# A change to a kernel

A Trainium2 kernel in raw Bass. Each change is traced through the code before it is run; then its result is given, and at the end why.

## The kernel

This version passes the check below.

~~~python
from contextlib import ExitStack
import concourse.bass as bass
from concourse import mybir
F32 = mybir.dt.float32
I32 = mybir.dt.int32
U32 = mybir.dt.uint32
ALU = mybir.AluOpType
ACT = mybir.ActivationFunctionType
AX_X = mybir.AxisListType.X
P = 128
EPS = 1e-5
def gnn_kernel(nc, x, src, dst, ea, We, be, W1, b1, W2, b2, gamma, beta, out):
    N, F = x.shape
    E, D = ea.shape
    WINDOWS = -(-N // P)
    TAIL = N - (WINDOWS - 1) * P
    G = 5
    SUPER = G * P
    SUPERS = E // SUPER
    RING = 5
    TURNS = SUPERS // RING
    ROWS = SUPERS // RING
    assert E % (SUPER * RING) == 0 and ROWS <= P and 4 * D == P and F * G <= 512
    FD = F + 1
    GROUP = 4
    GROUPS = -(-WINDOWS // GROUP)
    GN = GROUP * P
    LAST = WINDOWS - (GROUPS - 1) * GROUP
    BN = 500
    assert N % BN == 0 and GROUPS % 2 == 1
    xb_dram = nc.dram_tensor("xb_scratch", (WINDOWS * P, F), F32, kind="Internal").ap()
    g_dram = [nc.dram_tensor(f"g{h}_scratch", (WINDOWS * P, F), F32, kind="Internal").ap() for h in range(2)]
    span_dram = nc.dram_tensor("span_scratch", (SUPERS * 2,), I32, kind="Internal").ap()
    with ExitStack() as ctx:
        def sb(name, shape, dt=F32):
            return ctx.enter_context(nc.sbuf_tensor(name, shape, dt))
        def sem(name):
            return ctx.enter_context(nc.semaphore(name))
        bank = [ctx.enter_context(nc.psum_tensor(f"bank{i}", [P, 512], F32)) for i in range(8)]
        eaT_ps, seg_ps = bank[0], bank[3]
        emb_ps = [bank[1], bank[2]]
        ident = sb("ident", [P, P])
        node_i = sb("node_i", [P, P], I32)
        node = sb("node", [P, P])
        base_i = sb("base_i", [P, WINDOWS], I32)
        base = sb("base", [P, WINDOWS])
        eps = sb("eps", [P, 1])
        wide = sb("wide", [P, 4 * RING * SUPER])
        raw = {n: wide[0:ROWS, i * RING * SUPER:(i + 1) * RING * SUPER].bitcast(I32) for i, n in enumerate(("src", "dst"))}
        flt = {n: wide[0:ROWS, (2 + i) * RING * SUPER:(3 + i) * RING * SUPER] for i, n in enumerate(("src", "dst"))}
        h2T = wide[0:F, 0:WINDOWS * P]
        src_all = sb("src_all", [P, (SUPERS + RING) * G], U32)
        dst_all = sb("dst_all", [P, SUPERS * G])
        span_f = sb("span_f", [ROWS, RING, 2])
        span_n = sb("span_n", [ROWS, RING, 2], I32)
        span_w = sb("span_w", [ROWS, RING, 2], I32)
        span = sb("span", [1, SUPERS * 2], I32)
        xs = sb("xs", [P, WINDOWS * F])
        agg = sb("agg", [P, WINDOWS * FD])
        dis = sb("dis", [P, WINDOWS])
        inv = sb("inv", [P, WINDOWS])
        deg = sb("deg", [P, WINDOWS])
        root = sb("root", [P, WINDOWS])
        be_all = sb("be_all", [P, F])
        We4 = sb("We4", [P, 4 * F])
        W1_sb = sb("W1_sb", [F, F])
        W2_sb = sb("W2_sb", [F, F])
        cols = sb("cols", [F, 4])
        idx = sb("idx", [P, RING * G], U32)
        rows = sb("rows", [P, RING, G * F])
        ea_sb = sb("ea_sb", [P, RING, G * D])
        eaT = sb("eaT", [P, 2 * P])
        msg = sb("msg", [P, G * FD])
        hot = sb("hot", [P, SUPER])
        hs = sb("hs", [P, GROUP, F])
        yT = sb("yT", [F, GN])
        hT = sb("hT", [F, GN])
        hid = sb("hid", [F, GN])
        stats = sb("stats", [F, N // BN, 6])
        mv = sb("mv", [F, 2])
        bn = sb("bn", [F, 4])
        bnt = sb("bnt", [F, 1])
        lst = sb("lst", [P, GROUP, 6])
        lmv = sb("lmv", [P, GROUP, 2])
        lroot = sb("lroot", [P, GROUP])
        lrs = sb("lrs", [P, GROUP])
        agg3 = agg[:, :].rearrange("p (w f) -> p w f", f=FD)
        xs3 = xs[:, :].rearrange("p (w f) -> p w f", f=F)
        msg3 = msg[:, :].rearrange("p (g f) -> p g f", f=FD)
        hot3 = hot[:, :].rearrange("p (g n) -> p g n", n=P)
        stats2 = stats[:, :, :].rearrange("p n s -> p (n s)")
        s_raw = sem("s_raw")
        s_x = sem("s_x")
        s_w = sem("s_w")
        s_wz = sem("s_wz")
        s_xz = sem("s_xz")
        s_iota = sem("s_iota")
        s_const = sem("s_const")
        s_constf = sem("s_constf")
        s_flt = sem("s_flt")
        s_span = sem("s_span")
        s_spand = sem("s_spand")
        s_xb = sem("s_xb")
        s_tab = sem("s_tab")
        s_zero = sem("s_zero")
        idx_turned = sem("idx_turned")
        idx_taken = sem("idx_taken")
        held = sem("held")
        gathered = [sem(f"gathered{s}") for s in range(RING)]
        rows_free = sem("rows_free")
        ea_in = [sem(f"ea_in{s}") for s in range(RING)]
        ea_turned = sem("ea_turned")
        eaT_taken = sem("eaT_taken")
        embedded = sem("embedded")
        relu_done = sem("relu_done")
        hot_ready = sem("hot_ready")
        seg_done = sem("seg_done")
        acc_done = sem("acc_done")
        m_h = sem("m_h")
        m_T = sem("m_T")
        m_Tc = sem("m_Tc")
        m_1 = sem("m_1")
        m_1a = sem("m_1a")
        m_2 = sem("m_2")
        m_2a = sem("m_2a")
        m_st = sem("m_st")
        s_bn = sem("s_bn")
        s_bna = sem("s_bna")
        s_deg = sem("s_deg")
        s_dega = sem("s_dega")
        b_a = sem("b_a")
        b_T = sem("b_T")
        b_y = sem("b_y")
        ln = sem("ln")
        ln_v = sem("ln_v")
        ln_r = sem("ln_r")
        s_g = sem("s_g")
        s_res = sem("s_res")
        s_out = sem("s_out")
        block = ctx.enter_context(nc.Block())
        def hold(eng, semaphore, value):
            eng.wait_ge(semaphore, value)
            eng.sem_inc(held, 1)
        def nodes(t):
            return t.rearrange("(w p) f -> p w f", p=P)
        @block.sync
        def _(sp):
            for n, t in (("src", src), ("dst", dst)):
                sp.dma_start(raw[n], t.rearrange("(r e) -> r e", r=ROWS)).then_inc(s_raw, 16)
            sp.wait_ge(s_xz, 1)
            sp.dma_start(xs3[:, 0:WINDOWS - 1, :], nodes(x[0:N - TAIL, :])).then_inc(s_x, 16)
            sp.dma_start(xs3[0:TAIL, WINDOWS - 1, :], x[N - TAIL:N, :]).then_inc(s_x, 16)
            sp.dma_start(be_all[:, :], be.rearrange("(a f) -> a f", a=1).to_broadcast([P, F])).then_inc(s_x, 16)
            sp.wait_ge(s_wz, 1)
            for j in range(4):
                sp.dma_start(We4[j * D:(j + 1) * D, j * F:(j + 1) * F], We).then_inc(s_w, 16)
            sp.dma_start(W1_sb[:, :], W1).then_inc(s_w, 16)
            sp.dma_start(W2_sb[:, :], W2).then_inc(s_w, 16)
            for j, t in enumerate((b1, b2, gamma, beta)):
                sp.dma_start(cols[:, j:j + 1], t.rearrange("(f a) -> f a", a=1)).then_inc(s_w, 16)
            sp.wait_ge(s_span, 5)
            sp.dma_start(span_dram.rearrange("(r s) -> r s", r=ROWS),
                         span_w[:, :, :].rearrange("r k s -> r (k s)")).then_inc(s_spand, 16)
            sp.wait_ge(s_spand, 16)
            sp.dma_start(span[:, :], span_dram.rearrange("(a s) -> a s", a=1)).then_inc(s_spand, 16)
            sp.wait_ge(s_xb, 1)
            sp.dma_start(nodes(xb_dram), agg3[:, :, 0:F]).then_inc(s_tab, 16)
            ea_v = ea.rearrange("(k p g) d -> k p (g d)", p=P, g=G)
            with sp.Fori(0, TURNS) as t:
                for s in range(RING):
                    sp.wait_ge(ea_turned, t * RING + s + 1)
                    sp.dma_start(ea_sb[:, s, :], ea_v[bass.ds(t * RING + s, 1), :, :].rearrange("k p e -> (k p) e")
                                 ).then_inc(ea_in[s], 16)
            for h in range(2):
                sp.wait_ge(s_g, h + 1)
                sp.dma_start(nodes(g_dram[h]), agg3[:, :, 0:F]).then_inc(s_tab, 16)
            sp.wait_ge(s_res, GROUPS)
            sp.dma_start(nodes(out[0:N - TAIL, :]), xs3[:, 0:WINDOWS - 1, :]).then_inc(s_out, 16)
            sp.dma_start(out[N - TAIL:N, :], xs3[0:TAIL, WINDOWS - 1, :]).then_inc(s_out, 16)
            sp.wait_ge(s_out, 32)
        @block.gpsimd
        def _(pool):
            nc.gpsimd.memset(xs3[:, WINDOWS - 1, :], 0.0).then_inc(s_xz, 1)
            nc.gpsimd.memset(We4[:, :], 0.0).then_inc(s_wz, 1)
            nc.gpsimd.memset(ident[:, :], 0.0).then_inc(s_iota, 1)
            nc.gpsimd.memset(eps[:, :], EPS).then_inc(s_const, 1)
            nc.gpsimd.iota(node_i[:, :], pattern=[[1, P]], base=0, channel_multiplier=0).then_inc(s_const, 1)
            nc.gpsimd.iota(base_i[:, :], pattern=[[P, WINDOWS]], base=0, channel_multiplier=0).then_inc(s_const, 1)
            pool.wait_ge(s_iota, 1)
            nc.gpsimd.affine_select(out=ident[:, :], in_=ident[:, :], compare_op=ALU.not_equal, fill=1.0, base=0,
                                    pattern=[[-1, P]], channel_multiplier=1).then_inc(s_const, 1)
            pool.wait_ge(idx_taken, 2 * RING * G + 2)
            for p in range(3):
                table = [xb_dram, *g_dram][p]
                pool.wait_ge(s_tab, 16 * (p + 1))
                with pool.Fori(0, TURNS) as t:
                    for s in range(RING):
                        hold(pool, rows_free, t * RING + (p * SUPERS + s + 1))
                        for g in range(G):
                            pool.indirect_dma_start(
                                rows[:, s, g * F:(g + 1) * F], None, table,
                                bass.IndirectOffsetOnAxis(ap=idx[:, s * G + g:s * G + g + 1], axis=0),
                            ).then_inc(gathered[s], 16)
        def visits(eng, t, s):
            lo = eng.value_load(span[0:1, bass.ds(t * (2 * RING) + 2 * s, 1)], min_val=0, max_val=WINDOWS - 1)
            hi = eng.value_load(span[0:1, bass.ds(t * (2 * RING) + (2 * s + 1), 1)], min_val=0, max_val=WINDOWS - 1)
            return lo, hi + 1
        @block.tensor
        def _(pe):
            pe.wait_ge(s_const, 4)
            pe.wait_ge(s_flt, 2)
            for b in range(RING):
                for g in range(G):
                    if b:
                        pe.wait_ge(idx_taken, 2 * ((b - 1) * G + g + 1))
                    for i, n in enumerate(("src", "dst")):
                        v = flt[n][:, b * SUPER:(b + 1) * SUPER].rearrange("r (q g) -> r g q", g=G)[:, g, :]
                        nc.tensor.transpose(bank[g][:, i * P:i * P + ROWS], v, ident[0:ROWS, 0:ROWS]).then_inc(idx_turned, 1)
            seen = pe.alloc_register()
            pe.reg_mov(seen, 0)
            def segment(t, s, rhs, width):
                lo, hi = visits(pe, t, s)
                with pe.Fori(lo, hi):
                    n = pe.snap(seen)
                    pe.wait_ge(hot_ready, n + 1)
                    pe.wait_ge(acc_done, n + 1)
                    for g in range(G):
                        mm = nc.tensor.matmul(seg_ps[:, 0:width], hot3[:, g, :], rhs(g), start=(g == 0), stop=(g == G - 1))
                    mm.then_inc(seg_done, 1)
                    pe.reg_add(seen, seen, 1)
            def embed(t, s):
                k = t * RING + s
                pe.wait_ge(ea_in[s], t * 16 + 16)
                pe.wait_ge(eaT_taken, k + 1)
                nc.tensor.transpose(eaT_ps[:, 0:P], ea_sb[:, s, 0:P], ident[:, :])
                nc.tensor.transpose(eaT_ps[0:D, P:2 * P], ea_sb[:, s, P:P + D], ident[:, :]).then_inc(ea_turned, 1)
                pe.wait_ge(eaT_taken, k + 2)
                pe.wait_ge(rows_free, k + (RING if s == 0 else RING - 1))
                nc.tensor.matmul(emb_ps[s % 2][:, 0:4 * F], eaT[:, 0:P], We4[:, :], start=True, stop=True)
                nc.tensor.matmul(emb_ps[s % 2][:, 4 * F:5 * F], eaT[0:D, P:2 * P], We4[0:D, 0:F],
                                 start=True, stop=True).then_inc(embedded, 1)
            pe.wait_ge(s_w, 160)
            pe.wait_ge(s_spand, 32)
            pe.wait_ge(idx_taken, 2 * RING * G)
            embed(0, 0)
            def turn(t, last):
                for s in range(RING):
                    if s < RING - 1:
                        embed(t, s + 1)
                    elif not last:
                        embed(t + 1, 0)
                    pe.wait_ge(relu_done, t * RING + s + 1)
                    segment(t, s, lambda g: msg3[:, g, :], FD)
            with pe.Fori(0, TURNS - 1) as t:
                turn(t, False)
            turn(TURNS - 1, True)
            def mlp(j, nw):
                c = nw * P
                pe.wait_ge(m_h, j + 1)
                pe.wait_ge(m_Tc, j + 1)
                for i in range(nw):
                    tr = nc.tensor.transpose(bank[4][0:F, i * P:(i + 1) * P], hs[:, i, :], ident[:, :])
                tr.then_inc(m_T, 1)
                pe.wait_ge(m_Tc, j + 2)
                pe.wait_ge(m_1a, j + 1)
                nc.tensor.matmul(bank[5][0:F, 0:c], W1_sb[:, :], hT[:, 0:c], start=True, stop=True).then_inc(m_1, 1)
                pe.wait_ge(m_1a, j + 2)
                pe.wait_ge(m_2a, j + 1)
                nc.tensor.matmul(bank[6][0:F, 0:c], W2_sb[:, :], hid[:, 0:c], start=True, stop=True).then_inc(m_2, 1)
            with pe.Fori(0, GROUPS - 1) as j:
                mlp(j, GROUP)
            mlp(GROUPS - 1, LAST)
            def back(j, nw):
                pe.wait_ge(b_a, j + 1)
                pe.wait_ge(b_y, j + 1)
                for i in range(nw):
                    tr = nc.tensor.transpose(bank[4][:, i * F:(i + 1) * F], yT[:, i * P:(i + 1) * P], ident[0:F, 0:F])
                tr.then_inc(b_T, 1)
            with pe.Fori(0, GROUPS - 1) as j:
                back(j, GROUP)
            back(GROUPS - 1, LAST)
            for h in range(2):
                with pe.Fori(0, TURNS) as t:
                    for s in range(RING):
                        pe.wait_ge(gathered[s], t * (16 * G) + 16 * G * ((h + 1) * TURNS + 1))
                        segment(t, s, lambda g: rows[:, s, g * F:(g + 1) * F], F)
        @block.scalar
        def _(act):
            def take(t, s):
                k = t * RING + s
                act.wait_ge(embedded, k + 1)
                act.wait_ge(ea_turned, k + RING + 1)
                nc.scalar.copy(eaT[:, 0:P], eaT_ps[:, 0:P])
                nc.scalar.copy(eaT[0:D, P:2 * P], eaT_ps[0:D, P:2 * P]).then_inc(eaT_taken, 1)
            act.sem_inc(eaT_taken, 1)
            act.sem_inc(m_1a, 1)
            act.sem_inc(m_2a, 1)
            take(0, 0)
            def turn(t, last):
                for s in range(RING):
                    if s < RING - 1:
                        take(t, s + 1)
                    elif not last:
                        take(t + 1, 0)
                    act.wait_ge(rows_free, t * RING + (RING + s + 1))
                    nc.scalar.activation(msg3[:, :, 0:F], msg3[:, :, 0:F], ACT.Relu).then_inc(relu_done, 1)
            with act.Fori(0, TURNS - 1) as t:
                turn(t, False)
            turn(TURNS - 1, True)
            act.wait_ge(s_deg, 1)
            nc.scalar.activation(root[:, :], deg[:, :], ACT.Sqrt).then_inc(s_dega, 1)
            def mlp(j, nw):
                c = nw * P
                act.wait_ge(m_1, j + 2)
                act.wait_ge(m_2, j + 1)
                nc.scalar.activation(hid[:, 0:c], bank[5][0:F, 0:c], ACT.Relu, bias=cols[:, 0:1]).then_inc(m_1a, 1)
                act.wait_ge(m_2, j + 2)
                nc.scalar.activation(h2T[:, bass.ds(j * GN, c)], bank[6][0:F, 0:c], ACT.Identity, bias=cols[:, 1:2]).then_inc(m_2a, 1)
            act.sem_inc(m_2, 1)
            act.wait_ge(s_w, 160)
            with act.Fori(0, GROUPS - 1) as j:
                mlp(j, GROUP)
            mlp(GROUPS - 1, LAST)
            act.wait_ge(s_bn, 1)
            nc.scalar.activation(bn[:, 0:1], mv[:, 1:2], ACT.Sqrt, bias=eps[0:F, :]).then_inc(s_bna, 1)
            act.sem_inc(b_T, 1)
            act.wait_ge(s_bn, 5)
            def scale(j, nw):
                c = nw * P
                act.wait_ge(b_T, j + 1)
                nc.scalar.activation(yT[:, 0:c], h2T[:, bass.ds(j * GN, c)], ACT.Relu, bias=bn[:, 3:4], scale=bn[:, 2:3]).then_inc(b_a, 1)
            def ln_root(n):
                act.wait_ge(ln_v, n + 1)
                nc.scalar.activation(lroot[:, :], lmv[:, :, 1], ACT.Sqrt, bias=eps[:, :]).then_inc(ln_r, 1)
            with act.Fori(0, GROUPS - 1) as j:
                scale(j, GROUP)
                ln_root(j)
            scale(GROUPS - 1, LAST)
            ln_root(GROUPS - 1)
            with act.Fori(0, GROUPS) as j:
                ln_root(j + GROUPS)
        @block.vector
        def _(dve):
            dve.sem_inc(rows_free, RING)
            dve.sem_inc(ea_turned, RING)
            dve.sem_inc(embedded, 1)
            dve.sem_inc(acc_done, 1)
            dve.sem_inc(m_Tc, 1)
            dve.sem_inc(b_y, 1)
            nc.vector.memset(msg3[:, :, F:FD], 1.0).then_inc(s_constf, 1)
            nc.vector.memset(lmv[:, :, :], 1.0).then_inc(s_constf, 1)
            dve.wait_ge(s_raw, 32)
            for n in ("dst", "src"):
                nc.vector.tensor_copy(flt[n], raw[n]).then_inc(s_flt, 1)
            dve.wait_ge(s_flt, 1)
            d3 = flt["dst"].rearrange("r (k e) -> r k e", e=SUPER)
            nc.vector.tensor_reduce(span_f[:, :, 0], d3, AX_X, ALU.min).then_inc(s_span, 1)
            nc.vector.tensor_reduce(span_f[:, :, 1], d3, AX_X, ALU.max).then_inc(s_span, 1)
            dve.wait_ge(s_span, 2)
            nc.vector.tensor_scalar(span_f[:, :, :], span_f[:, :, :], float(N - 1), None, ALU.min).then_inc(s_span, 1)
            dve.wait_ge(s_span, 3)
            nc.vector.tensor_copy(span_n[:, :, :], span_f[:, :, :]).then_inc(s_span, 1)
            dve.wait_ge(s_span, 4)
            nc.vector.tensor_scalar(span_w[:, :, :], span_n[:, :, :], 7, None, ALU.arith_shift_right).then_inc(s_span, 1)
            dve.wait_ge(s_x, 48)
            nc.vector.tensor_tensor(agg3[:, :, 0:F], xs3, be_all[:, :].unsqueeze(1).to_broadcast([P, WINDOWS, F]),
                                    ALU.add).then_inc(s_xb, 1)
            dve.wait_ge(s_const, 4)
            nc.vector.tensor_copy(node[:, :], node_i[:, :]).then_inc(s_constf, 1)
            nc.vector.tensor_copy(base[:, :], base_i[:, :]).then_inc(s_constf, 1)
            srcv = src_all[:, 0:SUPERS * G].rearrange("q (r c) -> q c r", c=RING * G)
            dstv = dst_all[:, :].rearrange("q (r c) -> q c r", c=RING * G)
            for b in range(RING):
                for g in range(G):
                    for i, v in enumerate((srcv, dstv)):
                        dve.wait_ge(idx_turned, 2 * (b * G + g + 1))
                        nc.vector.tensor_copy(v[:, b * G + g, :],
                                              bank[g][:, i * P:i * P + ROWS]).then_inc(idx_taken, 1)
            dve.wait_ge(idx_taken, 2 * RING * G)
            for to in (idx[:, :], src_all[:, SUPERS * G:]):
                nc.vector.tensor_copy(to, src_all[:, 0:RING * G]).then_inc(idx_taken, 1)
            dve.wait_ge(s_tab, 16)
            nc.vector.memset(agg[:, :], 0.0).then_inc(s_zero, 1)
            dve.wait_ge(s_spand, 32)
            dve.wait_ge(s_constf, 4)
            dve.wait_ge(s_zero, 1)
            dve.wait_ge(idx_taken, 2 * RING * G + 2)
            def stage(t, s):
                nc.vector.tensor_copy(idx[:, s * G:(s + 1) * G], src_all[:, bass.ds(t * (RING * G) + (RING + s) * G, G)])
            seen = dve.alloc_register()
            dve.reg_mov(seen, 0)
            def accumulate(t, s, width):
                lo, hi = visits(dve, t, s)
                d = dst_all[:, bass.ds(t * (RING * G) + s * G, G)].unsqueeze(2).to_broadcast([P, G, P])
                with dve.Fori(lo, hi) as w:
                    n = dve.snap(seen)
                    nc.vector.scalar_tensor_tensor(out=hot3, in0=d, scalar=base[:, bass.ds(w, 1)],
                                                   in1=node[:, :].unsqueeze(1).to_broadcast([P, G, P]),
                                                   op0=ALU.subtract, op1=ALU.is_equal).then_inc(hot_ready, 1)
                    dve.wait_ge(seg_done, n + 1)
                    dve.wait_ge(acc_done, n + 1)
                    a = agg[:, bass.ds(w * FD, width)]
                    nc.vector.tensor_tensor(a, a, seg_ps[:, 0:width], ALU.add).then_inc(acc_done, 1)
                    dve.reg_add(seen, seen, 1)
            with dve.Fori(0, TURNS) as t:
                for s in range(RING):
                    dve.wait_ge(gathered[s], t * (16 * G) + 16 * G)
                    stage(t, s)
                    dve.wait_ge(embedded, t * RING + (s + 2))
                    nc.vector.tensor_tensor(msg3[:, :, 0:F], rows[:, s, :].rearrange("p (g f) -> p g f", f=F),
                                            emb_ps[s % 2][:, 0:G * F].rearrange("p (g f) -> p g f", f=F),
                                            ALU.add).then_inc(rows_free, 1)
                    accumulate(t, s, FD)
            n = dve.snap(seen)
            hold(dve, acc_done, n + 1)
            nc.vector.tensor_scalar(deg[:, :], agg3[:, :, F], 1.0, None, ALU.add).then_inc(s_deg, 1)
            dve.wait_ge(s_deg, 1)
            nc.vector.reciprocal(inv[:, :], deg[:, :]).then_inc(s_deg, 1)
            dve.wait_ge(s_dega, 1)
            nc.vector.reciprocal(dis[:, :], root[:, :]).then_inc(s_deg, 1)
            def mlp(j, nw):
                c = nw * P
                dve.wait_ge(m_T, j + 1)
                nc.vector.tensor_tensor(hs[:, 0:nw, :],
                                        agg[:, bass.ds(j * (GROUP * FD), nw * FD)].rearrange("p (w f) -> p w f", f=FD)[:, :, 0:F],
                                        xs[:, bass.ds(j * (GROUP * F), nw * F)].rearrange("p (w f) -> p w f", f=F),
                                        ALU.add).then_inc(m_h, 1)
                dve.wait_ge(m_T, j + 2)
                dve.wait_ge(m_1, j + 1)
                nc.vector.tensor_copy(hT[:, 0:c], bank[4][0:F, 0:c]).then_inc(m_Tc, 1)
            dve.sem_inc(m_1, 1)
            dve.sem_inc(m_T, 1)
            with dve.Fori(0, GROUPS - 1) as j:
                mlp(j, GROUP)
            mlp(GROUPS - 1, LAST)
            for c in range(N // BN):
                dve.wait_ge(m_2a, 1 + min(GROUPS, -(-(c + 1) * BN // GN)))
                nc.vector.bn_stats(stats[:, c, :], h2T[:, c * BN:(c + 1) * BN]).then_inc(m_st, 1)
            dve.wait_ge(m_st, N // BN)
            nc.vector.bn_aggr(mv[:, :], stats2).then_inc(s_bn, 1)
            dve.wait_ge(s_bna, 1)
            nc.vector.reciprocal(bn[:, 1:2], bn[:, 0:1]).then_inc(s_bn, 1)
            dve.wait_ge(s_bn, 2)
            nc.vector.tensor_tensor(bn[:, 2:3], bn[:, 1:2], cols[:, 2:3], ALU.mult).then_inc(s_bn, 1)
            dve.wait_ge(s_bn, 3)
            nc.vector.tensor_tensor(bnt[:, :], mv[:, 0:1], bn[:, 2:3], ALU.mult).then_inc(s_bn, 1)
            dve.wait_ge(s_bn, 4)
            nc.vector.tensor_tensor(bn[:, 3:4], cols[:, 3:4], bnt[:, :], ALU.subtract).then_inc(s_bn, 1)
            CH = 5
            def layer_norm(j, nw, m, done):
                w0 = j * GROUP
                xw = [xs[:, bass.ds((w0 + i) * F, F)] for i in range(nw)]
                hold(dve, ln, m * CH + 1)
                for i in range(nw):
                    st = nc.vector.bn_stats(lst[:, i, :], xw[i])
                st.then_inc(ln, 1)
                hold(dve, ln, m * CH + 2)
                for i in range(nw):
                    ag = nc.vector.bn_aggr(lmv[:, i, :], lst[:, i, :])
                ag.then_inc(ln_v, 1)
                dve.wait_ge(ln_r, m + 1)
                nc.vector.reciprocal(lrs[:, :], lroot[:, :]).then_inc(ln, 1)
                dve.wait_ge(ln, m * CH + 3)
                for i in range(nw):
                    ts = nc.vector.tensor_scalar(xw[i], xw[i], lmv[:, i, 0:1], lrs[:, i:i + 1], ALU.subtract, ALU.mult)
                ts.then_inc(ln, 1)
                if done is not None:
                    dve.wait_ge(ln, m * CH + 4)
            def first_norm(j, nw):
                w0 = j * GROUP
                xw = xs[:, bass.ds(w0 * F, nw * F)]
                dve.wait_ge(b_T, j + 2)
                nc.vector.tensor_tensor(xw, xw, bank[4][:, 0:nw * F], ALU.add).then_inc(b_y, 1)
                hold(dve, b_y, j + 2)
                layer_norm(j, nw, j, True)
                av = agg[:, bass.ds(w0 * FD, nw * FD)].rearrange("p (w f) -> p w f", f=FD)[:, :, 0:F]
                nc.vector.tensor_tensor(av, xw.rearrange("p (w f) -> p w f", f=F),
                                        dis[:, bass.ds(w0, nw)].unsqueeze(2).to_broadcast([P, nw, F]),
                                        ALU.mult).then_inc(ln, 2)
            dve.sem_inc(ln, 1)
            dve.wait_ge(s_deg, 3)
            with dve.Fori(0, GROUPS - 1) as j:
                first_norm(j, GROUP)
            first_norm(GROUPS - 1, LAST)
            dve.wait_ge(ln, GROUPS * CH + 1)
            dve.sem_inc(s_g, 1)
            for h in range(2):
                dve.wait_ge(s_tab, 16 * (h + 2))
                with dve.Fori(0, TURNS) as t:
                    for s in range(RING):
                        dve.wait_ge(gathered[s], t * (16 * G) + 16 * G * ((h + 1) * TURNS + 1))
                        stage(t, s)
                        accumulate(t, s, F)
                        dve.sem_inc(rows_free, 1)
                n = dve.snap(seen)
                hold(dve, acc_done, n + 1)
                if h == 0:
                    nc.vector.tensor_tensor(agg3[:, :, 0:F], agg3[:, :, 0:F],
                                            inv[:, :].unsqueeze(2).to_broadcast([P, WINDOWS, F]),
                                            ALU.mult).then_inc(s_g, 1)
                    dve.wait_ge(s_g, 2)
            def second_norm(j, nw):
                w0 = j * GROUP
                for i in range(nw):
                    xw = xs[:, bass.ds((w0 + i) * F, F)]
                    st = nc.vector.scalar_tensor_tensor(out=xw, in0=agg[:, bass.ds((w0 + i) * FD, F)],
                                                        scalar=dis[:, bass.ds(w0 + i, 1)], in1=xw,
                                                        op0=ALU.mult, op1=ALU.add)
                st.then_inc(b_y, 1)
                hold(dve, b_y, j + (GROUPS + 2))
                layer_norm(j, nw, j + GROUPS, True)
                dve.sem_inc(ln, 2)
                dve.sem_inc(s_res, 1)
            with dve.Fori(0, GROUPS - 1) as j:
                second_norm(j, GROUP)
            second_norm(GROUPS - 1, LAST)
_INS = ['x', 'src', 'dst', 'edge_attr_32', 'L0_gnn_We', 'L0_gnn_be', 'L0_gnn_W1', 'L0_gnn_b1',
        'L0_gnn_W2', 'L0_gnn_b2', 'L0_gnn_gamma', 'L0_gnn_beta']
_OUTS = [((12500, 96), 'float32')]
def kernel(**inputs):
    import numpy as _np
    import concourse.bacc as _bacc
    from concourse import mybir as _mybir
    from concourse.bass_utils import run_bass_kernel_spmd as _run
    nc = _bacc.Bacc("TRN2", target_bir_lowering=False, num_devices=1)
    arrays, args = {}, []
    for name in _INS:
        a = _np.ascontiguousarray(inputs[name])
        arrays[f"in_{name}_dram"] = a
        args.append(nc.dram_tensor(f"in_{name}_dram", a.shape, _mybir.dt.from_np(a.dtype), kind="ExternalInput").ap())
    for i, (shape, dtype) in enumerate(_OUTS):
        dt = _mybir.dt.from_np(_np.dtype(dtype))
        args.append(nc.dram_tensor(f"out_{i}_dram", shape, dt, kind="ExternalOutput").ap())
    gnn_kernel(nc, *args)
    r = _run(nc, [arrays], core_ids=[0])
    return r.results[0]["out_0_dram"]
~~~

## The check

Each version is built for the chip and then run in the instruction-level simulator with its race detector on. The run must end, and the outputs must be finite and agree with the reference within bounds. A version can fail by a data race, a semaphore race, a deadlock, NaN or inf, wrong values, a read of memory that it has not written, or a refusal by the build. The simulator fills memory that was never written with NaN and refuses most reads of bytes that still belong to an earlier tile.

## Change 1, to the kernel above

~~~diff
--- before.py
+++ after.py
@@ -30,14 +30,17 @@
     assert N % BN == 0 and GROUPS % 2 == 1
     xb_dram = nc.dram_tensor("xb_scratch", (WINDOWS * P, F), F32, kind="Internal").ap()
     g_dram = [nc.dram_tensor(f"g{h}_scratch", (WINDOWS * P, F), F32, kind="Internal").ap() for h in range(2)]
-    span_dram = nc.dram_tensor("span_scratch", (SUPERS * 2,), I32, kind="Internal").ap()
+    SPAN = 2 * RING + 2
+    assert SPAN % 4 == 0
+    span_dram = nc.dram_tensor("span_scratch", (TURNS, SPAN), I32, kind="Internal").ap()
     with ExitStack() as ctx:
         def sb(name, shape, dt=F32):
             return ctx.enter_context(nc.sbuf_tensor(name, shape, dt))
         def sem(name):
             return ctx.enter_context(nc.semaphore(name))
         bank = [ctx.enter_context(nc.psum_tensor(f"bank{i}", [P, 512], F32)) for i in range(8)]
-        eaT_ps, seg_ps = bank[0], bank[3]
+        eaT_ps = bank[0]
+        seg_ps = [bank[3], bank[4]]
         emb_ps = [bank[1], bank[2]]
         ident = sb("ident", [P, P])
         node_i = sb("node_i", [P, P], I32)
@@ -54,7 +57,7 @@
         span_f = sb("span_f", [ROWS, RING, 2])
         span_n = sb("span_n", [ROWS, RING, 2], I32)
         span_w = sb("span_w", [ROWS, RING, 2], I32)
-        span = sb("span", [1, SUPERS * 2], I32)
+        span = sb("span", [1, TURNS * SPAN], I32)
         xs = sb("xs", [P, WINDOWS * F])
         agg = sb("agg", [P, WINDOWS * FD])
         dis = sb("dis", [P, WINDOWS])
@@ -70,8 +73,8 @@
         rows = sb("rows", [P, RING, G * F])
         ea_sb = sb("ea_sb", [P, RING, G * D])
         eaT = sb("eaT", [P, 2 * P])
-        msg = sb("msg", [P, G * FD])
-        hot = sb("hot", [P, SUPER])
+        msg = sb("msg", [P, RING, G * FD])
+        hot = sb("hot", [P, RING, SUPER])
         hs = sb("hs", [P, GROUP, F])
         yT = sb("yT", [F, GN])
         hT = sb("hT", [F, GN])
@@ -86,8 +89,8 @@
         lrs = sb("lrs", [P, GROUP])
         agg3 = agg[:, :].rearrange("p (w f) -> p w f", f=FD)
         xs3 = xs[:, :].rearrange("p (w f) -> p w f", f=F)
-        msg3 = msg[:, :].rearrange("p (g f) -> p g f", f=FD)
-        hot3 = hot[:, :].rearrange("p (g n) -> p g n", n=P)
+        msg3 = [msg[:, s, :].rearrange("p (g f) -> p g f", f=FD) for s in range(RING)]
+        hot3 = [hot[:, s, :].rearrange("p (g n) -> p g n", n=P) for s in range(RING)]
         stats2 = stats[:, :, :].rearrange("p n s -> p (n s)")
         s_raw = sem("s_raw")
         s_x = sem("s_x")
@@ -116,6 +119,9 @@
         hot_ready = sem("hot_ready")
         seg_done = sem("seg_done")
         acc_done = sem("acc_done")
+        more_hot = sem("more_hot")
+        more_seg = sem("more_seg")
+        more_acc = sem("more_acc")
         m_h = sem("m_h")
         m_T = sem("m_T")
         m_Tc = sem("m_Tc")
@@ -159,10 +165,12 @@
             for j, t in enumerate((b1, b2, gamma, beta)):
                 sp.dma_start(cols[:, j:j + 1], t.rearrange("(f a) -> f a", a=1)).then_inc(s_w, 16)
             sp.wait_ge(s_span, 5)
-            sp.dma_start(span_dram.rearrange("(r s) -> r s", r=ROWS),
-                         span_w[:, :, :].rearrange("r k s -> r (k s)")).then_inc(s_spand, 16)
-            sp.wait_ge(s_spand, 16)
-            sp.dma_start(span[:, :], span_dram.rearrange("(a s) -> a s", a=1)).then_inc(s_spand, 16)
+            own = span_w[:, :, :].rearrange("r k s -> r (k s)")
+            sp.dma_start(span_dram[:, 0:2 * RING], own).then_inc(s_spand, 16)
+            sp.dma_start(span_dram[0:TURNS - 1, 2 * RING:SPAN], own[1:ROWS, 0:2]).then_inc(s_spand, 16)
+            sp.dma_start(span_dram[TURNS - 1:TURNS, 2 * RING:SPAN], own[0:1, 0:2]).then_inc(s_spand, 16)
+            sp.wait_ge(s_spand, 48)
+            sp.dma_start(span[:, :], span_dram.rearrange("(a r) s -> a (r s)", a=1)).then_inc(s_spand, 16)
             sp.wait_ge(s_xb, 1)
             sp.dma_start(nodes(xb_dram), agg3[:, :, 0:F]).then_inc(s_tab, 16)
             ea_v = ea.rearrange("(k p g) d -> k p (g d)", p=P, g=G)
@@ -201,10 +209,10 @@
                                 rows[:, s, g * F:(g + 1) * F], None, table,
                                 bass.IndirectOffsetOnAxis(ap=idx[:, s * G + g:s * G + g + 1], axis=0),
                             ).then_inc(gathered[s], 16)
-        def visits(eng, t, s):
-            lo = eng.value_load(span[0:1, bass.ds(t * (2 * RING) + 2 * s, 1)], min_val=0, max_val=WINDOWS - 1)
-            hi = eng.value_load(span[0:1, bass.ds(t * (2 * RING) + (2 * s + 1), 1)], min_val=0, max_val=WINDOWS - 1)
-            return lo, hi + 1
+        def spans(eng, t):
+            _, v = nc.values_load_multi_w_load_instructions(
+                span[0:1, bass.ds(t * SPAN, SPAN)], engines=[eng.engine], min_val=0, max_val=WINDOWS - 1)
+            return [(v[2 * i], v[2 * i + 1]) for i in range(RING + 1)]
         @block.tensor
         def _(pe):
             pe.wait_ge(s_const, 4)
@@ -216,18 +224,24 @@
                     for i, n in enumerate(("src", "dst")):
                         v = flt[n][:, b * SUPER:(b + 1) * SUPER].rearrange("r (q g) -> r g q", g=G)[:, g, :]
                         nc.tensor.transpose(bank[g][:, i * P:i * P + ROWS], v, ident[0:ROWS, 0:ROWS]).then_inc(idx_turned, 1)
-            seen = pe.alloc_register()
-            pe.reg_mov(seen, 0)
-            def segment(t, s, rhs, width):
-                lo, hi = visits(pe, t, s)
-                with pe.Fori(lo, hi):
-                    n = pe.snap(seen)
-                    pe.wait_ge(hot_ready, n + 1)
-                    pe.wait_ge(acc_done, n + 1)
+            pe_more = pe.alloc_register("pe_more")
+            pe.reg_mov(pe_more, 0)
+            def segment(k, s, span_s, rhs, width):
+                def products():
                     for g in range(G):
-                        mm = nc.tensor.matmul(seg_ps[:, 0:width], hot3[:, g, :], rhs(g), start=(g == 0), stop=(g == G - 1))
-                    mm.then_inc(seg_done, 1)
-                    pe.reg_add(seen, seen, 1)
+                        mm = nc.tensor.matmul(seg_ps[s % 2][:, 0:width], hot3[s][:, g, :], rhs(g),
+                                              start=(g == 0), stop=(g == G - 1))
+                    return mm
+                pe.wait_ge(hot_ready, k + 1)
+                pe.wait_ge(acc_done, k + (2 if s == 0 else 1))
+                products().then_inc(seg_done, 1)
+                first, last = span_s
+                with pe.If(last > first):
+                    with pe.Fori(first, last):
+                        pe.wait_ge(more_hot, pe.snap(pe_more) + 1)
+                        products().then_inc(more_seg, 1)
+                        pe.reg_add(pe_more, pe_more, 1)
+                        hold(pe, more_acc, pe.snap(pe_more) + 1)
             def embed(t, s):
                 k = t * RING + s
                 pe.wait_ge(ea_in[s], t * 16 + 16)
@@ -240,17 +254,18 @@
                 nc.tensor.matmul(emb_ps[s % 2][:, 4 * F:5 * F], eaT[0:D, P:2 * P], We4[0:D, 0:F],
                                  start=True, stop=True).then_inc(embedded, 1)
             pe.wait_ge(s_w, 160)
-            pe.wait_ge(s_spand, 32)
+            pe.wait_ge(s_spand, 64)
             pe.wait_ge(idx_taken, 2 * RING * G)
             embed(0, 0)
             def turn(t, last):
+                sp_t = spans(pe, t)
                 for s in range(RING):
                     if s < RING - 1:
                         embed(t, s + 1)
                     elif not last:
                         embed(t + 1, 0)
                     pe.wait_ge(relu_done, t * RING + s + 1)
-                    segment(t, s, lambda g: msg3[:, g, :], FD)
+                    segment(t * RING + s, s, sp_t[s], lambda g: msg3[s][:, g, :], FD)
             with pe.Fori(0, TURNS - 1) as t:
                 turn(t, False)
             turn(TURNS - 1, True)
@@ -281,9 +296,10 @@
             back(GROUPS - 1, LAST)
             for h in range(2):
                 with pe.Fori(0, TURNS) as t:
+                    sp_t = spans(pe, t)
                     for s in range(RING):
                         pe.wait_ge(gathered[s], t * (16 * G) + 16 * G * ((h + 1) * TURNS + 1))
-                        segment(t, s, lambda g: rows[:, s, g * F:(g + 1) * F], F)
+                        segment(t * RING + ((h + 1) * SUPERS + s), s, sp_t[s], lambda g: rows[:, s, g * F:(g + 1) * F], F)
         @block.scalar
         def _(act):
             def take(t, s):
@@ -303,7 +319,7 @@
                     elif not last:
                         take(t + 1, 0)
                     act.wait_ge(rows_free, t * RING + (RING + s + 1))
-                    nc.scalar.activation(msg3[:, :, 0:F], msg3[:, :, 0:F], ACT.Relu).then_inc(relu_done, 1)
+                    nc.scalar.activation(msg3[s][:, :, 0:F], msg3[s][:, :, 0:F], ACT.Relu).then_inc(relu_done, 1)
             with act.Fori(0, TURNS - 1) as t:
                 turn(t, False)
             turn(TURNS - 1, True)
@@ -344,10 +360,11 @@
             dve.sem_inc(rows_free, RING)
             dve.sem_inc(ea_turned, RING)
             dve.sem_inc(embedded, 1)
-            dve.sem_inc(acc_done, 1)
+            dve.sem_inc(acc_done, 2)
+            dve.sem_inc(more_acc, 1)
             dve.sem_inc(m_Tc, 1)
             dve.sem_inc(b_y, 1)
-            nc.vector.memset(msg3[:, :, F:FD], 1.0).then_inc(s_constf, 1)
+            nc.vector.memset(msg[:, :, :], 1.0).then_inc(s_constf, 1)
             nc.vector.memset(lmv[:, :, :], 1.0).then_inc(s_constf, 1)
             dve.wait_ge(s_raw, 32)
             for n in ("dst", "src"):
@@ -381,38 +398,56 @@
                 nc.vector.tensor_copy(to, src_all[:, 0:RING * G]).then_inc(idx_taken, 1)
             dve.wait_ge(s_tab, 16)
             nc.vector.memset(agg[:, :], 0.0).then_inc(s_zero, 1)
-            dve.wait_ge(s_spand, 32)
+            dve.wait_ge(s_spand, 64)
             dve.wait_ge(s_constf, 4)
             dve.wait_ge(s_zero, 1)
             dve.wait_ge(idx_taken, 2 * RING * G + 2)
             def stage(t, s):
                 nc.vector.tensor_copy(idx[:, s * G:(s + 1) * G], src_all[:, bass.ds(t * (RING * G) + (RING + s) * G, G)])
-            seen = dve.alloc_register()
-            dve.reg_mov(seen, 0)
-            def accumulate(t, s, width):
-                lo, hi = visits(dve, t, s)
+            dve_more = dve.alloc_register("dve_more")
+            dve.reg_mov(dve_more, 0)
+            def one_hot(t, s, w):
                 d = dst_all[:, bass.ds(t * (RING * G) + s * G, G)].unsqueeze(2).to_broadcast([P, G, P])
-                with dve.Fori(lo, hi) as w:
-                    n = dve.snap(seen)
-                    nc.vector.scalar_tensor_tensor(out=hot3, in0=d, scalar=base[:, bass.ds(w, 1)],
-                                                   in1=node[:, :].unsqueeze(1).to_broadcast([P, G, P]),
-                                                   op0=ALU.subtract, op1=ALU.is_equal).then_inc(hot_ready, 1)
-                    dve.wait_ge(seg_done, n + 1)
-                    dve.wait_ge(acc_done, n + 1)
+                return nc.vector.scalar_tensor_tensor(
+                    out=hot3[s], in0=d, scalar=base[:, bass.ds(w, 1)],
+                    in1=node[:, :].unsqueeze(1).to_broadcast([P, G, P]), op0=ALU.subtract, op1=ALU.is_equal)
+            def accumulate(k, t, s, span_s, width):
+                def add(w):
                     a = agg[:, bass.ds(w * FD, width)]
-                    nc.vector.tensor_tensor(a, a, seg_ps[:, 0:width], ALU.add).then_inc(acc_done, 1)
-                    dve.reg_add(seen, seen, 1)
-            with dve.Fori(0, TURNS) as t:
+                    return nc.vector.tensor_tensor(a, a, seg_ps[s % 2][:, 0:width], ALU.add)
+                first, last = span_s
+                dve.wait_ge(seg_done, k + 1)
+                dve.wait_ge(acc_done, k + 2)
+                add(first).then_inc(acc_done, 1)
+                with dve.If(last > first):
+                    with dve.Fori(first, last) as w:
+                        n = dve.snap(dve_more)
+                        one_hot(t, s, w + 1).then_inc(more_hot, 1)
+                        dve.wait_ge(more_seg, n + 1)
+                        add(w + 1).then_inc(more_acc, 1)
+                        dve.reg_add(dve_more, dve_more, 1)
+                        hold(dve, more_acc, n + 2)
+            def combine(t, s):
+                dve.wait_ge(gathered[s], t * (16 * G) + 16 * G)
+                stage(t, s)
+                dve.wait_ge(embedded, t * RING + (s + 2))
+                nc.vector.tensor_tensor(msg3[s][:, :, 0:F], rows[:, s, :].rearrange("p (g f) -> p g f", f=F),
+                                        emb_ps[s % 2][:, 0:G * F].rearrange("p (g f) -> p g f", f=F),
+                                        ALU.add).then_inc(rows_free, 1)
+            one_hot(0, 0, spans(dve, 0)[0][0]).then_inc(hot_ready, 1)
+            combine(0, 0)
+            def turn(t, last):
+                sp_t = spans(dve, t)
                 for s in range(RING):
-                    dve.wait_ge(gathered[s], t * (16 * G) + 16 * G)
-                    stage(t, s)
-                    dve.wait_ge(embedded, t * RING + (s + 2))
-                    nc.vector.tensor_tensor(msg3[:, :, 0:F], rows[:, s, :].rearrange("p (g f) -> p g f", f=F),
-                                            emb_ps[s % 2][:, 0:G * F].rearrange("p (g f) -> p g f", f=F),
-                                            ALU.add).then_inc(rows_free, 1)
-                    accumulate(t, s, FD)
-            n = dve.snap(seen)
-            hold(dve, acc_done, n + 1)
+                    if s < RING - 1 or not last:
+                        tn, sn = (t, s + 1) if s < RING - 1 else (t + 1, 0)
+                        one_hot(tn, sn, sp_t[s + 1][0]).then_inc(hot_ready, 1)
+                        combine(tn, sn)
+                    accumulate(t * RING + s, t, s, sp_t[s], FD)
+            with dve.Fori(0, TURNS - 1) as t:
+                turn(t, False)
+            turn(TURNS - 1, True)
+            dve.wait_ge(acc_done, SUPERS + 2)
             nc.vector.tensor_scalar(deg[:, :], agg3[:, :, F], 1.0, None, ALU.add).then_inc(s_deg, 1)
             dve.wait_ge(s_deg, 1)
             nc.vector.reciprocal(inv[:, :], deg[:, :]).then_inc(s_deg, 1)
@@ -486,14 +521,21 @@
             dve.sem_inc(s_g, 1)
             for h in range(2):
                 dve.wait_ge(s_tab, 16 * (h + 2))
-                with dve.Fori(0, TURNS) as t:
+                def hop_turn(t, last):
+                    sp_t = spans(dve, t)
                     for s in range(RING):
+                        if s < RING - 1 or not last:
+                            tn, sn = (t, s + 1) if s < RING - 1 else (t + 1, 0)
+                            one_hot(tn, sn, sp_t[s + 1][0]).then_inc(hot_ready, 1)
                         dve.wait_ge(gathered[s], t * (16 * G) + 16 * G * ((h + 1) * TURNS + 1))
                         stage(t, s)
-                        accumulate(t, s, F)
+                        accumulate(t * RING + ((h + 1) * SUPERS + s), t, s, sp_t[s], F)
                         dve.sem_inc(rows_free, 1)
-                n = dve.snap(seen)
-                hold(dve, acc_done, n + 1)
+                one_hot(0, 0, spans(dve, 0)[0][0]).then_inc(hot_ready, 1)
+                with dve.Fori(0, TURNS - 1) as t:
+                    hop_turn(t, False)
+                hop_turn(TURNS - 1, True)
+                dve.wait_ge(acc_done, (h + 2) * SUPERS + 2)
                 if h == 0:
                     nc.vector.tensor_tensor(agg3[:, :, 0:F], agg3[:, :, 0:F],
                                             inv[:, :].unsqueeze(2).to_broadcast([P, WINDOWS, F]),
~~~

### Trace

1. The diff, in order.
 - `span_dram` becomes `(TURNS, 12)`. `seg_ps` becomes banks 3 and 4. `span` grows, and `msg` and `hot` get RING=5 slots.
 - New semaphores are `more_hot`, `more_seg` and `more_acc`.
 - The sync queue writes the spans with three DMAs and reads them back with one, so `s_spand` reaches 64. `visits` becomes `spans`, which loads 12 values.
 - PE `segment` does the first window outside a loop and the rest under `If`. ACT uses `msg3[s]`.
 - DVE seeds `acc_done` with 2 and `more_acc` with 1, and memsets all of `msg`. `one_hot`, `combine` and `accumulate` run one supertile ahead.
 - The hop loop issues the next one-hot before `stage` and `accumulate`.

2. Span table. The main columns 0..9 are row r of `own`. Columns 10..11 take `own[1:ROWS, 0:2]` for rows 0..TURNS-2 and row 0 for the last row. ROWS equals TURNS, so the shapes match and every byte is written. The regions are disjoint, and `wait_ge(s_spand, 48)` covers all three writes. PE and DVE wait for 64, the full total. `sp_t[5][0]` is the first window of turn t+1, as `one_hot(t + 1, 0, ...)` needs.

3. Space. E is not printed, but `ROWS <= P` bounds it. At 125 turns, in bytes per partition:
 - wide 51200, src_all 12600, dst_all 12500, span 6000, xs 37632, agg 38024: 157956.
 - rows 9600, ea_sb 3200, eaT 1024, msg 9700, hot 12800: 36324, giving 194280.
 - ident and the node tiles 1536, base pair 784, dis to root 1568, be_all, We4, W1 and W2 2688, hs 1536, yT, hT and hid 6144, stats 600: 14856, giving 209136.
 - Small tiles 428, giving 209564.
 - 128 turns add 744. The Trainium skill's SBUF page leaves about 208 KiB, 212992 bytes. About 2.7 KB remains before padding, so it fits.

4. PSUM banks. Does PE overwrite a bank whose sum is unread? `acc_done` is 2 plus finished first adds. For s=1..4 the bank was last used by k-2, and `k + 1` means adds through k-2 are done. For s=0 the previous tile has s=4, the same bank 3, and `k + 2` requires add k-1. At k=0 the seed 2 meets it. At k=SUPERS (hop start) it asks SUPERS+2, which is the phase total. Bank 4 also serves index transposes, `mlp` and `back`. The first is closed by `idx_taken`, the second by `m_h` after `acc_done >= SUPERS + 2`, and the last by `s_g`, `s_tab` and `gathered`. These accesses are ordered.

5. Extra windows. With first=3, last=4: DVE issues add(3), then `one_hot(..., w + 1)` with `more_hot` 1. PE waits 1, writes the same bank, and raises `more_seg` to 1. DVE adds, `more_acc` becomes 2, and both sides hold for 2. ScalarE/VectorE queues are strict FIFO by the PSUM page, and the one-hot follows the add that reads the bank. The next round starts at n=1 and waits 2, 2 and 3. Counts agree.

6. Slot reuse. `one_hot` and `combine` for k+1 write slot (k+1)%5, last read by tile k-4. `accumulate(k-4)` waited for `seg_done` and any `more_seg`. The memset of all `msg` includes the ones column and is covered by `s_constf` 4. Relu on k and combine on k+1 use different slots.

7. Deadlock in phase one. DVE `combine(k+1)` needs `embedded` k+3, produced by PE `embed(k+1)`, issued before `segment(k)`. When its s is 0 that needs `rows_free` k+6, which `combine(k)` gives. ACT relu k needs `combine(k)`. Hop tiles need a gather whose slot was freed five tiles back. No cycle.

8. `idx` in phase one. `stage` is followed by the `tensor_tensor` carrying `rows_free`, a completion increment on a later VectorE instruction. The pool then reads a finished `idx`.

9. `idx` in the hops. Here `rows_free` comes from `dve.sem_inc(rows_free, 1)`, a separate instruction. Before the change the order was `stage`, one-hot with `hot_ready`, `wait_ge(seg_done, n + 1)`. PE's product required that one-hot, which stood behind `stage`, so `seg_done` implied `stage` had finished.

10. After the change, hop h=0, t=0, s=0 has k=SUPERS. DVE issues the one-hot for s=1, waits `gathered[0]`, issues `stage(0, 0)` writing `idx[:, 0:5]`, then waits `seg_done >= SUPERS + 1` and `acc_done >= SUPERS + 2`. Does either cover this `stage`? `seg_done` SUPERS+1 comes from PE's product on slot 0, whose one-hot was issued before the loop. `acc_done` SUPERS+2 was reached in phase one. Neither covers it. The add is issued and `sem_inc` follows at once, with nothing waiting on that add.

11. The reader: pool at p=1, t=1, s=0 waits `rows_free >= RING + SUPERS + 1`. The value was RING+SUPERS after phase one, so exactly that `sem_inc` releases it. It then reads `idx[:, 0:1]` to `idx[:, 4:5]` for the indirect DMAs.

12. Can the gap be real? The one-hot for the next tile has 640 elements. If `gathered[0]` is already complete, PE can finish product 0 while that one-hot still runs, with `stage` queued behind it. The Trainium skill's PSUM page says a sequencer-only increment waits for earlier instructions to be dispatched, not completed. At a middle tile k, `acc_done` k+2 names add k-1, also ahead of `stage`. The same opening exists every trip.

13. Does an extra window close it? Its `more_hot` one-hot stands behind `stage`, so `more_seg` proves completion, but only when last > first. Otherwise the `If` body is skipped. The kernel elsewhere waits on `ln` before `sem_inc(s_res, 1)`, consistent with such an increment not being a completion.

14. Weighing. Spans, banks, slots, counts and space close. The remaining fault is the unordered `stage` write of `idx` against the pool's gather read in the hops. Stale indices could follow, but the detector should meet the unordered pair first. A pass would require the separate increment to be treated as following `stage`'s completion. The forecast is a data race.

Verdict before the run: it fails with a data race (chance of passing: 27 in 100).

### Result

The version failed with a data race.

~~~text
RaceCondition: Single-core race (core 0)
READ(idx) without proper synchronization with prior op WRITE(idx) which is DVE instruction #3214, but this READ is only synchronized with DVE instructions through #3212.
Prior Instruction I-3671 : DVE TensorCopy out=[dt.uint32@idx_set:[[25, 128], [1, 5]]] in=[dt.uint32@src_all_set:R[DVE_tmp_3676][[3150, 128], [1, 5]]] 
Current Instruction I-266 :  PL DMACopy out=[dt.float32@rows_set:[[2400, 128], [1, 96]]] in=[dt.float32@g0_scratch_set:[[96, 12544], [1, 96]], dt.uint32@idx_set:[[25, 128], [1, 1]], R[Pool_last_index_264]] queue=qPoolDynamic mode=Copy oob_is_err=True cce_op=AluOpType.bypass single_packet=False ant_dge_precooked=False  update:S[gathered0]+=16
~~~

## Trying a fix

Steps 9 to 11 found this. DVE #3214 is the TensorCopy of `stage` into `idx`; I-266 is the pool's gather from `g0_scratch`, covered only through #3212. The hop's `sem_inc` of `rows_free` must first wait for `accumulate`'s own first add, queued behind `stage`: `acc_done` k + 3.

~~~diff
--- before.py
+++ after.py
@@ -531,4 +531,5 @@
                         stage(t, s)
                         accumulate(t * RING + ((h + 1) * SUPERS + s), t, s, sp_t[s], F)
+                        dve.wait_ge(acc_done, t * RING + ((h + 1) * SUPERS + s + 3))
                         dve.sem_inc(rows_free, 1)
                 one_hot(0, 0, spans(dve, 0)[0][0]).then_inc(hot_ready, 1)
~~~

The seed of 2 plus adds 0 through k makes k + 3, so the wait needs tile k's add, which is already issued and cannot deadlock. That add completes behind `stage` in the VectorE queue, so `rows_free` then carries the write to the pool. The last tile waits for 3 * SUPERS + 2, as the final wait does. Phase one already ran. The remaining risk is a fault later in the hops or norms that this race hid. Chance of passing: 88 in 100.

The patched version passed the check.

The run confirms that the added wait orders the hop's `idx` write before the pool's gather; the patched version was not run on a chip. It cures the fault. Its price is a stricter order: the next one-hot is issued only after tile k's add completes. The try's "must first wait for `accumulate`'s own first add" is too strong: a semaphore raised by `stage`'s copy would also do. The `acc_done` wait at the end of each hop is now redundant.

## Why change 1 failed

The deciding rule comes from the Trainium skill's PSUM page: a sequencer-only increment waits for earlier instructions to be dispatched, not completed. Before the change, the tile's one-hot stood behind `stage`, so `seg_done` implied that the write had finished. A chip could therefore gather with the previous turn's indices (not run).

The trace in hindsight. The forecast was right. Steps 9 to 11 decided it: the old `seg_done` cover, its loss, and the release at `RING + SUPERS + 1`, which recounts correctly.

Step 1 is wrong that `accumulate` runs one supertile ahead: only `one_hot` and, in phase one, `combine` do. Step 12's "The same opening exists every trip" is too wide: what the last turn of hop h=0 stages is gathered only after `s_tab`, which follows that hop's final `acc_done` wait, and what the last turn of h=1 stages is never gathered.

Another slip is in step 4: "For s=1..4 the bank was last used by k-2". For s=1 it is k-3, since k-2 has s=4 and uses bank 3 while s=1 uses bank 4. The wait is still sufficient, because `k + 1` covers adds through k-2.

The byte total recounts to 209564; the message's 3150 fixes SUPERS at 625 and TURNS at 125. The result settles step 14's doubt: the checker does not take the separate increment as following completion of `stage`. The patched version keeps that increment and passes, because a wait for the later add now stands before it.

To carry over. When a producer is moved ahead to pipeline a loop, list every other write that its semaphore chain used to prove finished. A following separate `sem_inc` does not by itself prove an engine write complete; attach the increment to that write or to a later engine instruction of the same in-order queue, or put a wait for the completion of one of them, or an explicit drain of that engine, before the separate increment.
